# A change to a kernel

A Trainium2 kernel in Tile for eight cores. Each change is traced through the code before it is run; then its result is given, and at the end why.

## The inputs

From the reference program:

~~~python
kernel_name = 'mk_adj_preln_d4_adj_64_1af81e'
~~~

The reference program's inputs, by name, type and shape, before any split over the cores:

~~~text
x: bfloat16 [4096, 64]
adj: bfloat16 [4096, 4096]
L0_gnn_r: bfloat16 [1]
L0_gnn_w_att: bfloat16 [128, 1]
L0_gnn_b_att: bfloat16 [1]
L1_gnn_W: bfloat16 [128, 64]
L1_gnn_b: bfloat16 [64]
L2_gnn_W: bfloat16 [2, 128, 64]
L3_gnn_weight: bfloat16 [64, 64]
L3_gnn_bias: bfloat16 [64]
~~~

## The kernel

This version passes the check below.

~~~python
import contextlib
import concourse.bass as bass
from concourse import mybir
from concourse.masks import make_identity
F32 = mybir.dt.float32
BF = mybir.dt.bfloat16
I16 = mybir.dt.int16
ALU = mybir.AluOpType
AF = mybir.ActivationFunctionType
AX = mybir.AxisListType.X
GROUPS = [list(range(8))]
K = 84
BIG = 1.0e9
TMAX = 0.9999998807907104
ATMAX2 = 16.635532333438686
YMIN = 1.0e-7
FLOOR = 5.0e-8
DSC = 2.0 ** -40
LDSC = 13.862943611198906
def input_shard_spec():
    rows = (("core_a", "core_b", "hbm"), None)
    return {"adj": rows, "x": rows}
def kernel(tc, ins, outs):
    nc = tc.nc
    x, adj = ins["x"], ins["adj"]
    out = outs[0]
    V, A, G, PE = nc.vector, nc.scalar, nc.gpsimd, nc.tensor
    def load_table(set_id):
        A.add_instruction(mybir.InstLoadActFuncSet(
            name=nc.get_next_instruction_name(), engine=mybir.EngineType.Activation,
            ins=[], outs=[], act_func_set_id=set_id))
    with tc.sbuf_pool(name="cst", bufs=1) as cst, tc.sbuf_pool(name="wrk", bufs=2) as wrk, \
            contextlib.ExitStack() as es, \
            tc.manual_schedule(engines={mybir.EngineType.Activation, mybir.EngineType.PE}):
        stp = es.enter_context(tc.sbuf_pool(name="stp", bufs=1))
        def ct(shape, dt, name):
            return cst.tile(shape, dt, name=name)
        def bc(ap, n=4, d=64):
            return ap.unsqueeze(2).broadcast_to([128, n, d])
        xo = ct([128, 4, 64], BF, "xo")
        nc.sync.dma_start(out=xo[:], in_=x.rearrange("(s p) d -> p s d", p=128))
        rb = ct([128, 1], BF, "rb")
        nc.scalar.dma_start(out=rb[:], in_=ins["L0_gnn_r"][:].partition_broadcast(128))
        wat = ct([128, 128], BF, "wat")
        nc.scalar.dma_start(out=wat[:], in_=ins["L0_gnn_w_att"][:, 0].partition_broadcast(128))
        bb = ct([128, 1], BF, "bb")
        nc.sync.dma_start(out=bb[:], in_=ins["L0_gnn_b_att"][:].partition_broadcast(128))
        load_table(6)
        idn = ct([128, 128], BF, "idn")
        make_identity(nc, idn[:])
        epsv = ct([128, 1], F32, "epsv")
        V.memset(epsv[:], 1e-5)
        lnb = ct([128, 1], F32, "lnb")
        V.memset(lnb[:], 1.0e-30)
        yb = ct([128, 1], F32, "yb")
        V.memset(yb[:], -LDSC)
        def s4(name):
            return ct([128, 4], F32, name)
        def s1(name):
            return ct([128, 1], F32, name)
        rf = s1("rf")
        V.tensor_copy(out=rf[:], in_=rb[:])
        bf = s1("bf")
        V.tensor_copy(out=bf[:], in_=bb[:])
        c = s1("c")
        V.tensor_tensor(out=c[:], in0=rf[:], in1=rf[:], op=ALU.mult)
        V.reciprocal(out=c[:], in_=c[:])
        nc_ = s1("nc_")
        V.tensor_scalar(out=nc_[:], in0=c[:], scalar1=-1.0, scalar2=None, op0=ALU.mult)
        c2 = s1("c2")
        V.tensor_scalar(out=c2[:], in0=c[:], scalar1=2.0, scalar2=None, op0=ALU.mult)
        rabs = s1("rabs")
        V.scalar_tensor_tensor(out=rabs[:], in0=rf[:], scalar=-1.0, in1=rf[:], op0=ALU.mult, op1=ALU.max)
        sc = s1("sc")
        V.reciprocal(out=sc[:], in_=rabs[:])
        lsc = s1("lsc")
        A.activation(out=lsc[:], in_=sc[:], func=AF.Ln)
        nlsc = s1("nlsc")
        V.tensor_scalar(out=nlsc[:], in0=lsc[:], scalar1=-1.0, scalar2=None, op0=ALU.mult)
        lmx = s1("lmx")
        V.tensor_scalar(out=lmx[:], in0=rabs[:], scalar1=1.0 - 0.004, scalar2=None, op0=ALU.mult)
        A.activation(out=lmx[:], in_=lmx[:], func=AF.Ln)
        JT = ct([128, 8, 512], BF, "JT")
        V.memset(JT[:], 0.0)
        IT = ct([128, 4, 512], BF, "IT")
        V.memset(IT[:], 0.0)
        jn = stp.tile([128, 4, K], BF, name="jn")
        G.memset(jn[:], 0.0)
        G.memset(jn[:, :, 76:79], 1.0)
        gn32 = ct([128, 4, 34], F32, "gn")
        G.memset(gn32[:], 0.0)
        gn = gn32[:].bitcast(BF)
        IN = stp.tile([128, 4, 4, K], BF, name="IN")
        G.memset(IN[:], 0.0)
        G.memset(IN[:, 3, :, 81:84], 1.0)
        sm = s4("sm")
        V.tensor_reduce(out=sm[:], in_=xo[:], axis=AX, op=ALU.add)
        V.tensor_scalar(out=sm[:], in0=sm[:], scalar1=-1.0 / 64, scalar2=None, op0=ALU.mult)
        xc = stp.tile([128, 4, 64], F32, name="xc")
        V.tensor_tensor(out=xc[:], in0=xo[:], in1=bc(sm[:]), op=ALU.add)
        sq = stp.tile([128, 4, 64], F32, name="sq")
        V.tensor_tensor(out=sq[:], in0=xc[:], in1=xc[:], op=ALU.mult)
        s2 = s4("s2")
        V.tensor_reduce(out=s2[:], in_=sq[:], axis=AX, op=ALU.add)
        A.activation(out=s2[:], in_=s2[:], func=AF.Ln, scale=1.0 / 64, bias=epsv[:])
        rstd = s4("rstd")
        A.activation(out=rstd[:], in_=s2[:], func=AF.Exp, scale=-0.5)
        h = gn[:, :, 0:64]
        V.scalar_tensor_tensor(out=h, in0=xc[:], scalar=0.0, in1=bc(rstd[:]), op0=ALU.max, op1=ALU.mult)
        V.tensor_tensor(out=sq[:], in0=h, in1=h, op=ALU.mult)
        ybb = ct([128, 4, 3], F32, "ybb")
        y2 = ybb[:, :, 0]
        V.tensor_reduce(out=ybb[:, :, 0:1], in_=sq[:], axis=AX, op=ALU.add)
        G.tensor_copy(out=jn[:, :, 0:64], in_=h)
        ly = s4("ly")
        V.tensor_scalar(out=ly[:], in0=y2, scalar1=1e-15, scalar2=None, op0=ALU.max)
        A.activation(out=ly[:], in_=ly[:], func=AF.Ln)
        nn = s4("nn")
        A.activation(out=nn[:], in_=ly[:], func=AF.Exp, scale=0.5)
        tau = s4("tau")
        A.activation(out=tau[:], in_=ly[:], func=AF.Exp, scale=-0.5)
        bj = s4("bj")
        V.tensor_scalar(out=bj[:], in0=y2, scalar1=nc_[:], scalar2=1.0, op0=ALU.mult, op1=ALU.add)
        sgn = ct([128, 4, 2], F32, "sgn")
        pos, neg = sgn[:, :, 0], sgn[:, :, 1]
        V.tensor_scalar(out=pos, in0=bj[:], scalar1=0.0, scalar2=None, op0=ALU.is_ge)
        V.tensor_scalar(out=neg, in0=bj[:], scalar1=0.0, scalar2=None, op0=ALU.is_lt)
        babs = s4("babs")
        V.scalar_tensor_tensor(out=babs[:], in0=bj[:], scalar=-1.0, in1=bj[:], op0=ALU.mult, op1=ALU.max)
        V.tensor_scalar(out=babs[:], in0=babs[:], scalar1=FLOOR, scalar2=None, op0=ALU.max)
        V.tensor_scalar(out=nn[:], in0=nn[:], scalar1=sc[:], scalar2=TMAX, op0=ALU.mult, op1=ALU.min)
        lp = s4("lp")
        A.activation(out=lp[:], in_=nn[:], func=AF.Ln, bias=1.0)
        lm = s4("lm")
        A.activation(out=lm[:], in_=nn[:], func=AF.Ln, scale=-1.0, bias=1.0)
        load_table(2)
        rbabs = gn32[:, :, 33]
        V.reciprocal(out=rbabs, in_=babs[:])
        g1 = s4("g1")
        V.tensor_scalar(out=g1[:], in0=y2, scalar1=c[:], scalar2=1.0, op0=ALU.mult, op1=ALU.add)
        V.tensor_copy(out=gn[:, :, 64], in_=g1[:])
        V.tensor_tensor(out=gn[:, :, 65], in0=g1[:], in1=gn[:, :, 64], op=ALU.subtract)
        pr = stp.tile([128, 2, 4, 64], BF, name="pr")
        lr = ct([128, 2, 4], F32, "lr")
        for a in range(2):
            V.tensor_tensor(out=pr[:, a], in0=h, in1=wat[:, 64 * a:64 * a + 64].unsqueeze(1).broadcast_to([128, 4, 64]), op=ALU.mult)
        V.tensor_reduce(out=lr[:], in_=pr[:], axis=AX, op=ALU.add)
        V.tensor_tensor(out=ybb[:, :, 1:3], in0=sgn[:], in1=bc(babs[:], 4, 2), op=ALU.mult)
        def split3(E, src, dst, cols, n, tag):
            a, m, l = cols
            r = ct([128, 4, n], F32, "sp" + tag)
            E.tensor_copy(out=dst[:, :, a:a + n], in_=src)
            E.tensor_tensor(out=r[:], in0=src, in1=dst[:, :, a:a + n], op=ALU.subtract)
            E.tensor_copy(out=dst[:, :, m:m + n], in_=r[:])
            E.tensor_tensor(out=dst[:, :, l:l + n], in0=r[:], in1=dst[:, :, m:m + n], op=ALU.subtract)
        split3(V, ybb[:], jn, (64, 67, 70), 3, "y")
        V.tensor_copy(out=jn[:, :, 73:75], in_=jn[:, :, 64:65].broadcast_to([128, 4, 2]))
        V.tensor_copy(out=jn[:, :, 75:76], in_=jn[:, :, 67:68])
        V.tensor_copy(out=jn[:, :, 79:81], in_=sgn[:])
        V.tensor_tensor(out=lp[:], in0=lp[:], in1=lm[:], op=ALU.subtract)
        V.tensor_scalar(out=lp[:], in0=lp[:], scalar1=rabs[:], scalar2=0.5, op0=ALU.mult, op1=ALU.mult)
        V.tensor_tensor(out=tau[:], in0=tau[:], in1=lp[:], op=ALU.mult)
        V.tensor_tensor(out=lr[:], in0=lr[:], in1=tau[:].unsqueeze(1).broadcast_to([128, 2, 4]), op=ALU.mult)
        split3(V, lr[:, 1, :].unsqueeze(2), jn, (81, 82, 83), 1, "r")
        jt = stp.tile([K, 512], BF, name="jt")
        GN32 = ct([128, 8, 4, 34], F32, "GN")
        GN = GN32[:].bitcast(BF)
        adjT = ct([128, 32, 512], BF, "adjT")
        with tc.psum_pool(name="pst", bufs=1) as pst:
            pt = pst.tile([K, 4, 128], BF, name="pt")
            for s in range(4):
                PE.transpose(pt[:, s, :], jn[:, s, :], idn[:])
            V.tensor_copy(out=jt[:], in_=pt[:].rearrange("p a b -> p (a b)"))
            with tc.collective(replica_groups=GROUPS, shared_outs=[GN32[:], JT[0:K]], sems=2) as cc:
                rg, ra = cc.sems
                cc.remote_dma_broadcast_einops(GN32[:].rearrange("p r s f -> p r (s f)"), gn32[:].rearrange("p s f -> p (s f)"),
                                               remote_sem=rg, repeat="R p f -> S p R f")
                cc.remote_dma_broadcast_einops(JT[0:K], jt[:], remote_sem=ra, repeat="R p f -> S p R f")
                cc.wait_inc(rg, 16, acquire=[GN32[:]])
                cc.wait_inc(ra, 16, acquire=[JT[0:K]])
            G.tensor_tensor(out=jt[0:1, 0:8], in0=GN[0:1, :, 0, 0], in1=JT[0:1, :, 0], op=ALU.add)
            G.tensor_copy(out=gn[0:1, 0, 0:1], in_=jn[0:1, 0, 0:1])
            G.tensor_tensor(out=adjT[0:1, 0:32:4, 0], in0=jt[0:1, 0:8], in1=gn[0:1, 0, 0:1].broadcast_to([1, 8]), op=ALU.add)
            for q in range(8):
                nc.sync.dma_start_transpose(out=adjT[:, 4 * q:4 * q + 4, :], in_=adj[:, 512 * q:512 * q + 512])
            lown = s4("lown")
            V.tensor_scalar(out=lown[:], in0=lr[:, 0, :], scalar1=bf[:], scalar2=None, op0=ALU.add)
            split3(V, lown[:].unsqueeze(2), IN[:, 3, :, :], (76, 77, 78), 1, "l")
            kap = s4("kap")
            V.tensor_scalar(out=kap[:], in0=rbabs, scalar1=c[:], scalar2=None, op0=ALU.mult)
            km2 = s4("km2")
            V.tensor_scalar(out=km2[:], in0=kap[:], scalar1=-2.0, scalar2=None, op0=ALU.mult)
            hs = stp.tile([128, 4, 64], F32, name="hs")
            V.tensor_tensor(out=hs[:], in0=jn[:, :, 0:64], in1=bc(km2[:]), op=ALU.mult)
            V.tensor_copy(out=IN[:, 0, :, 0:64], in_=hs[:])
            V.tensor_tensor(out=IN[:, 1, :, 0:64], in0=hs[:], in1=IN[:, 0, :, 0:64], op=ALU.subtract)
            split3(V, kap[:].unsqueeze(2), IN[:, 0, :, :], (64, 73, 74), 1, "k")
            V.tensor_copy(out=IN[:, 0, :, 67:68], in_=IN[:, 0, :, 64:65])
            V.tensor_copy(out=IN[:, 0, :, 70:71], in_=IN[:, 0, :, 64:65])
            V.tensor_copy(out=IN[:, 0, :, 75:76], in_=IN[:, 0, :, 73:74])
            kx = s4("kx")
            V.tensor_tensor(out=kx[:], in0=kap[:], in1=y2, op=ALU.mult)
            split3(V, kx[:].unsqueeze(2), IN[:, 0, :, :], (76, 77, 78), 1, "x")
            V.tensor_scalar(out=IN[:, 0, :, 65:72:3], in0=neg.unsqueeze(2).broadcast_to([128, 4, 3]), scalar1=-1.0, scalar2=None, op0=ALU.mult)
            V.tensor_scalar(out=IN[:, 0, :, 66:73:3], in0=pos.unsqueeze(2).broadcast_to([128, 4, 3]), scalar1=-1.0, scalar2=None, op0=ALU.mult)
            V.tensor_scalar(out=IN[:, 2, :, 79], in0=neg, scalar1=BIG, scalar2=None, op0=ALU.mult)
            V.tensor_scalar(out=IN[:, 2, :, 80], in0=pos, scalar1=BIG, scalar2=None, op0=ALU.mult)
            for q in (3, 0, 1, 2):
                pi = pst.tile([K, 4, 128], BF, name="pi%d" % q)
                for s in range(4):
                    PE.transpose(pi[:, s, :], IN[:, q, s, :], idn[:])
                A.activation(out=IT[0:K, q, :], in_=pi[:].rearrange("p a b -> p (a b)"), func=AF.Copy)
        idn2 = ct([128, 128], BF, "idn2")
        G.tensor_scalar(out=idn2[:], in0=idn[:], scalar1=2.0, scalar2=None, op0=ALU.mult)
        onec = ct([128, 1], BF, "onec")
        G.memset(onec[:], 1.0)
        tri = ct([128, 128], BF, "tri")
        car = ct([128, 32], BF, "car")
        wbias = ct([128, 1], F32, "wbias")
        G.memset(wbias[:], 12800.0 - 32768.0)
        G.memset(tri[:], 0.0)
        G.affine_select(out=tri[:], in_=tri[:], compare_op=ALU.is_ge, fill=-128.0, base=0, pattern=[[1, 128]], channel_multiplier=-1)
        G.affine_select(out=tri[:], in_=tri[:], compare_op=ALU.not_equal, fill=32768.0, base=0, pattern=[[1, 128]], channel_multiplier=-1)
        G.memset(car[:], 0.0)
        G.affine_select(out=car[0:32, :], in_=car[0:32, :], compare_op=ALU.is_ge, fill=-128.0, base=0, pattern=[[1, 32]], channel_multiplier=-1)
        w1 = ct([64, 2, 64], BF, "w1")
        nc.scalar.dma_start(out=w1[:], in_=ins["L1_gnn_W"].rearrange("(a d) f -> d a f", a=2))
        w2 = ct([64, 2, 2, 64], BF, "w2")
        nc.scalar.dma_start(out=w2[:], in_=ins["L2_gnn_W"].rearrange("h (a d) f -> d h a f", a=2))
        w3 = ct([64, 64], BF, "w3")
        nc.scalar.dma_start(out=w3[:], in_=ins["L3_gnn_weight"][:, :])
        b1b = ct([128, 64], BF, "b1b")
        nc.scalar.dma_start(out=b1b[:], in_=ins["L1_gnn_b"][:].partition_broadcast(128))
        b3b = ct([128, 64], BF, "b3b")
        nc.scalar.dma_start(out=b3b[:], in_=ins["L3_gnn_bias"][:].partition_broadcast(128))
        es.close()
        lat = es.enter_context(tc.sbuf_pool(name="lat", bufs=1))
        bpool = lat
        B = lat.tile([128, 32, 512], BF, name="B")
        blk_es = contextlib.ExitStack()
        blk = blk_es.enter_context(tc.sbuf_pool(name="blk", bufs=3))
        blw = blk_es.enter_context(tc.sbuf_pool(name="blw", bufs=8))
        v = ct([128, 4, 66], F32, "v")
        NQ = 16
        AHEAD = 8
        with tc.manual_schedule(engines={mybir.EngineType.DVE, mybir.EngineType.Pool}), \
                tc.psum_pool(name="psu", bufs=3) as psu, tc.psum_pool(name="psz", bufs=2) as psz, \
                tc.psum_pool(name="psv", bufs=1) as psv:
            va = psv.tile([128, 4, 128], F32, name="va")
            st = [dict() for _ in range(NQ)]
            def rs_of(q, u):
                t = 2 * q + u
                return t // 4, t % 4
            def jts(q, u):
                r, s = rs_of(q, u)
                return JT[:, r, 128 * s:128 * s + 128]
            def rbs(q, u):
                r, s = rs_of(q, u)
                return GN32[:, r, s, 33:34]
            def Bq(q):
                return B[:, 2 * q:2 * q + 2, :].rearrange("p a b -> p (a b)")
            def sigma(q):
                px = psz.tile([128, 2, 512], F32, name="pz")
                for u in range(2):
                    PE.matmul(px[:, u, :], jts(q, u), IT[:, 3, :], start=True, stop=True)
                A.activation(out=Bq(q), in_=px[:].rearrange("p a b -> p (a b)"), func=AF.Sigmoid)
            def mask(q):
                G.tensor_tensor(out=Bq(q), in0=Bq(q), in1=adjT[:, 2 * q:2 * q + 2, :].rearrange("p a b -> p (a b)"), op=ALU.mult)
            def dist(q, act, pool):
                wb = blw.tile([128, 1024], BF, name="wb")
                D = blw.tile([128, 1024], BF, name="D")
                for u in range(2):
                    pu = psu.tile([128, 512], F32, name="pu")
                    PE.matmul(pu[:], jts(q, u), IT[:, 0, :], start=True, stop=False)
                    PE.matmul(pu[:], jts(q, u), IT[:, 1, :], start=False, stop=True)
                    sl = slice(512 * u, 512 * u + 512)
                    if act and u == 1:
                        A.activation(out=wb[:, sl], in_=pu[:], func=AF.Abs, scale=rbs(q, u))
                    else:
                        V.tensor_scalar(out=wb[:, sl], in0=pu[:], scalar1=rbs(q, u), scalar2=YMIN, op0=ALU.mult, op1=ALU.max)
                V.tensor_scalar(out=D[:], in0=wb[:], scalar1=1.0, scalar2=None, op0=ALU.add)
                (G if pool else V).tensor_tensor(out=D[:], in0=D[:], in1=wb[:], op=ALU.mult)
                st[q].update(wb=wb, D=D)
            def rootd(q):
                lD = blk.tile([128, 1024], F32, name="lD", bufs=2)
                A.activation(out=lD[:], in_=st[q]["D"][:], func=AF.Ln, scale=DSC, bias=lnb[:])
                Y = blk.tile([128, 1024], BF, name="Y")
                A.activation(out=Y[:], in_=lD[:], func=AF.Exp, scale=-0.5, bias=yb[:])
                st[q]["Y"] = Y
            def zsum(q):
                P = st[q]["D"]
                V.tensor_tensor(out=P[:], in0=P[:], in1=st[q]["Y"][:], op=ALU.mult)
                pz = psz.tile([128, 2, 512], F32, name="pz")
                wb = st[q]["wb"]
                for u in range(2):
                    PE.matmul(pz[:, u, :], idn2[:], wb[:, 512 * u:512 * u + 512], start=True, stop=False)
                    PE.matmul(pz[:, u, :], jts(q, u), IT[:, 2, :], start=False, stop=False)
                for u in range(2):
                    PE.matmul(pz[:, u, :], idn2[:], P[:, 512 * u:512 * u + 512], start=False, stop=True)
                st[q]["pz"] = pz
            def logz(q):
                Lg = blk.tile([128, 1024], BF, name="Lg")
                A.activation(out=Lg[:], in_=st[q]["pz"][:].rearrange("p a b -> p (a b)"), func=AF.Ln, bias=1.0)
                st[q]["Lg"] = Lg
            def weigh(q):
                Lg, Y = st[q]["Lg"], st[q]["Y"]
                for u in range(2):
                    sl = slice(512 * u, 512 * u + 512)
                    V.tensor_scalar(out=Lg[:, sl], in0=Lg[:, sl], scalar1=ATMAX2, scalar2=rbs(q, u), op0=ALU.min, op1=ALU.mult)
                V.tensor_tensor(out=Lg[:], in0=Lg[:], in1=Y[:], op=ALU.mult)
                V.tensor_tensor(out=Lg[:], in0=Lg[:], in1=Bq(q), op=ALU.mult)
            def agg(q):
                W = st[q]["Lg"]
                for u in range(2):
                    t = 2 * q + u
                    for s in range(4):
                        PE.matmul(va[:, s, 0:66], W[:, 512 * u + 128 * s:512 * u + 128 * s + 128], GN[:, t // 4, t % 4, 0:66],
                                  start=(t == 0 and s == 0), stop=(t == 31), skip_group_check=True)
            def nonzero(q):
                V.tensor_scalar(out=Bq(q), in0=adjT[:, 2 * q:2 * q + 2, :].rearrange("p a b -> p (a b)"), scalar1=0.0, scalar2=None, op0=ALU.not_equal)
            def count(q):
                for u in range(2):
                    t = 2 * q + u
                    for s in range(4):
                        PE.matmul(va[:, s, 66 + t:67 + t], B[:, t, 128 * s:128 * s + 128], onec[:], start=False, stop=True, skip_group_check=True)
            MA = 12
            for q in range(NQ):
                sigma(q)
                if q < AHEAD:
                    dist(q, False, False)
                if q < MA:
                    mask(q)
            load_table(6)
            for k in range(NQ + 5):
                if k < NQ:
                    rootd(k)
                if 0 <= k - 1 < NQ:
                    zsum(k - 1)
                if 0 <= k - 2 < NQ:
                    logz(k - 2)
                if AHEAD <= k - 1 + AHEAD < NQ:
                    dist(k - 1 + AHEAD, True, True)
                if k % 2 == 1 and MA + k // 2 < NQ:
                    mask(MA + k // 2)
                if 0 <= k - 2 < NQ:
                    weigh(k - 2)
                if 0 <= k - 3 < NQ:
                    agg(k - 3)
                    nonzero(k - 3)
                if 0 <= k - 5 < NQ:
                    count(k - 5)
            V.tensor_copy(out=v[:], in_=va[:, :, 0:66])
            cnt = ct([128, 4, 32], BF, "cnt")
            V.tensor_copy(out=cnt[:], in_=va[:, :, 66:98])
        blk_es.close()
        late = es.enter_context(tc.sbuf_pool(name="late", bufs=1))
        Wt = B
        pa = es.enter_context(tc.psum_pool(name="pa", bufs=1))
        psx = es.enter_context(tc.psum_pool(name="psx", bufs=3))
        cT = ct([128, 512], BF, "cT")
        G.memset(cT[:], 0.0)
        def counts():
            pc = psx.tile([32, 4, 128], BF, name="pw")
            for s in range(4):
                PE.transpose(pc[:, s, :], cnt[:, s, :], idn[:])
            A.activation(out=cT[0:32, :], in_=pc[:].rearrange("p a b -> p (a b)"), func=AF.Copy)
        wnext = [0]
        def weights(n):
            for t in range(wnext[0], min(32, wnext[0] + n)):
                pw = psx.tile([128, 512], F32, name="pw")
                PE.matmul(pw[:], tri[:], Wt[:, t, :], start=True, stop=False)
                PE.matmul(pw[:], car[:, t:t + 1].broadcast_to([128, 128]), cT[:], start=False, stop=True)
                A.activation(out=Wt[:, t, :].bitcast(I16), in_=pw[:], func=AF.Relu, bias=wbias[:])
            wnext[0] = min(32, wnext[0] + n)
        def big(name, dt=F32):
            return wrk.tile([128, 4, 64], dt, name=name)
        def w4(name):
            return wrk.tile([128, 4], F32, name=name)
        def rowsum(dst, a, b):
            t = big("rs")
            V.tensor_tensor(out=t[:], in0=a, in1=b, op=ALU.mult)
            V.tensor_reduce(out=dst, in_=t[:], axis=AX, op=ALU.add)
        def powr(dst, src, e, scale=1.0, bias=0.0):
            t = w4("lnt")
            A.activation(out=t[:], in_=src, func=AF.Ln, scale=scale, bias=bias)
            A.activation(out=dst, in_=t[:], func=AF.Exp, scale=e)
        acl = s4("acl")
        V.tensor_scalar(out=acl[:], in0=bj[:], scalar1=1e-15, scalar2=None, op0=ALU.max)
        racl = s4("racl")
        V.reciprocal(out=racl[:], in_=acl[:])
        gi = s4("gi")
        V.scalar_tensor_tensor(out=gi[:], in0=acl[:], scalar=0.5, in1=rbabs, op0=ALU.mult, op1=ALU.mult)
        cB = s4("cB")
        V.tensor_tensor(out=cB[:], in0=bj[:], in1=gi[:], op=ALU.mult)
        cx2 = s4("cx2")
        V.tensor_scalar(out=cx2[:], in0=y2, scalar1=c[:], scalar2=None, op0=ALU.mult)
        sox = s4("sox")
        V.tensor_reduce(out=sox[:], in_=xo[:], axis=AX, op=ALU.add)
        counts()
        weights(2)
        hv = w4("hv")
        rowsum(hv[:], h, v[:, :, 0:64])
        sv = w4("sv")
        V.tensor_tensor(out=sv[:], in0=v[:, :, 64], in1=v[:, :, 65], op=ALU.add)
        t1 = big("t1")
        G.tensor_tensor(out=t1[:], in0=v[:, :, 0:64], in1=bc(cB[:]), op=ALU.mult)
        cA = w4("cA")
        V.scalar_tensor_tensor(out=cA[:], in0=hv[:], scalar=c2[:], in1=sv[:], op0=ALU.mult, op1=ALU.subtract)
        V.tensor_tensor(out=cA[:], in0=cA[:], in1=gi[:], op=ALU.mult)
        sup = big("sup")
        V.tensor_tensor(out=sup[:], in0=h, in1=bc(cA[:]), op=ALU.mult)
        V.tensor_tensor(out=sup[:], in0=sup[:], in1=t1[:], op=ALU.add)
        un2 = w4("un2")
        rowsum(un2[:], sup[:], sup[:])
        weights(2)
        lu = w4("lu")
        V.tensor_scalar(out=lu[:], in0=un2[:], scalar1=1e-15, scalar2=None, op0=ALU.max)
        A.activation(out=lu[:], in_=lu[:], func=AF.Ln)
        un = w4("un")
        A.activation(out=un[:], in_=lu[:], func=AF.Exp, scale=0.5, bias=lsc[:])
        uinv = w4("uinv")
        A.activation(out=uinv[:], in_=lu[:], func=AF.Exp, scale=-0.5, bias=nlsc[:])
        hsu = w4("hsu")
        rowsum(hsu[:], h, sup[:])
        th = w4("th")
        V.tensor_tensor(out=th[:], in0=un[:], in1=racl[:], op=ALU.mult)
        V.tensor_scalar(out=th[:], in0=th[:], scalar1=40.0, scalar2=None, op0=ALU.min)
        A.activation(out=th[:], in_=th[:], func=AF.Exp, scale=2.0)
        V.tensor_scalar(out=un[:], in0=th[:], scalar1=1.0, scalar2=None, op0=ALU.add)
        V.reciprocal(out=un[:], in_=un[:])
        V.scalar_tensor_tensor(out=th[:], in0=th[:], scalar=-1.0, in1=un[:], op0=ALU.add, op1=ALU.mult)
        weights(4)
        sf = w4("sf")
        V.tensor_tensor(out=sf[:], in0=th[:], in1=uinv[:], op=ALU.mult)
        n1 = w4("n1")
        V.scalar_tensor_tensor(out=n1[:], in0=hsu[:], scalar=c2[:], in1=sf[:], op0=ALU.mult, op1=ALU.mult)
        ys = w4("ys")
        V.tensor_tensor(out=ys[:], in0=un2[:], in1=sf[:], op=ALU.mult)
        V.scalar_tensor_tensor(out=ys[:], in0=ys[:], scalar=c[:], in1=sf[:], op0=ALU.mult, op1=ALU.mult)
        V.tensor_scalar(out=n1[:], in0=n1[:], scalar1=1.0, scalar2=None, op0=ALU.add)
        dn = w4("dn")
        V.tensor_tensor(out=dn[:], in0=cx2[:], in1=ys[:], op=ALU.mult)
        V.tensor_tensor(out=dn[:], in0=dn[:], in1=n1[:], op=ALU.add)
        V.tensor_scalar(out=dn[:], in0=dn[:], scalar1=1e-15, scalar2=None, op0=ALU.max)
        V.reciprocal(out=dn[:], in_=dn[:])
        V.tensor_tensor(out=n1[:], in0=n1[:], in1=ys[:], op=ALU.add)
        V.tensor_tensor(out=n1[:], in0=n1[:], in1=dn[:], op=ALU.mult)
        n2 = w4("n2")
        V.tensor_tensor(out=n2[:], in0=bj[:], in1=sf[:], op=ALU.mult)
        V.tensor_tensor(out=n2[:], in0=n2[:], in1=dn[:], op=ALU.mult)
        o0 = big("o0")
        t2 = big("t2")
        V.tensor_tensor(out=o0[:], in0=h, in1=bc(n1[:]), op=ALU.mult)
        V.tensor_tensor(out=t2[:], in0=sup[:], in1=bc(n2[:]), op=ALU.mult)
        V.tensor_tensor(out=o0[:], in0=o0[:], in1=t2[:], op=ALU.add)
        on = w4("on")
        rowsum(on[:], o0[:], o0[:])
        V.tensor_scalar(out=on[:], in0=on[:], scalar1=1e-15, scalar2=None, op0=ALU.max)
        A.activation(out=on[:], in_=on[:], func=AF.Ln)
        A.activation(out=on[:], in_=on[:], func=AF.Exp, scale=-0.5, bias=lmx[:])
        so = w4("so")
        V.tensor_reduce(out=so[:], in_=o0[:], axis=AX, op=ALU.add)
        V.tensor_scalar(out=on[:], in0=on[:], scalar1=1.0, scalar2=None, op0=ALU.min)
        weights(3)
        xr = ct([128, 4, 64], F32, "xr")
        V.tensor_tensor(out=o0[:], in0=o0[:], in1=bc(on[:]), op=ALU.mult)
        V.tensor_tensor(out=xr[:], in0=o0[:], in1=xo[:], op=ALU.add)
        V.tensor_tensor(out=so[:], in0=so[:], in1=on[:], op=ALU.mult)
        V.tensor_tensor(out=so[:], in0=so[:], in1=sox[:], op=ALU.add)
        ev = [[late.tile([128, 8, 2, 66 if i == 0 else 64], BF, name="ev%d%d" % (i, k)) for k in range(2)] for i in range(2)]
        evf = late.tile([128, 8, 2, 2, 64], BF, name="evf")
        if True:
            def stats(src, total=None):
                m = w4("lnm")
                if total is None:
                    V.tensor_reduce(out=m[:], in_=src, axis=AX, op=ALU.add)
                V.tensor_scalar(out=m[:], in0=m[:] if total is None else total, scalar1=-1.0 / 64, scalar2=None, op0=ALU.mult)
                xcb = big("xcb", BF)
                V.tensor_tensor(out=xcb[:], in0=src, in1=bc(m[:]), op=ALU.add)
                va_ = w4("lnv")
                rowsum(va_[:], xcb[:], xcb[:])
                rs = w4("lnr")
                powr(rs[:], va_[:], -0.5, scale=1.0 / 64, bias=epsv[:])
                return xcb, rs
            def transposed(hb, relu):
                ph = pa.tile([64, 4, 128], BF, name="ph")
                for s in range(4):
                    PE.transpose(ph[:, s, :], hb[:, s, :], idn[:])
                hT = wrk.tile([64, 4, 128], BF, name="hT")
                if relu:
                    V.tensor_scalar(out=hT[:], in0=ph[:], scalar1=0.0, scalar2=None, op0=ALU.max)
                else:
                    V.tensor_copy(out=hT[:], in_=ph[:])
                return hT
            def project(hT, w, n):
                py = pa.tile([128, 4, n], F32, name="py", padded_shape=[128, 4, 128])
                for s in range(4):
                    PE.matmul(py[:, s, :], hT[:, s, :], w, start=True, stop=True, skip_group_check=True)
                return py
            def evac(dst, src, rs):
                if rs is None:
                    V.tensor_copy(out=dst, in_=src)
                else:
                    V.tensor_tensor(out=dst, in0=src, in1=bc(rs[:]), op=ALU.mult)
            def gather(bufs, mine, n):
                with tc.collective(replica_groups=GROUPS, shared_outs=[bufs[0][:], bufs[1][:]], sems=2) as cc:
                    for k in range(2):
                        cc.remote_dma_broadcast_einops(bufs[k][:].rearrange("p r s f -> p r (s f)"),
                                                       mine[:, 2 * k:2 * k + 2, :].rearrange("p s f -> p (s f)"),
                                                       remote_sem=cc.sems[k], repeat="R p f -> S p R f")
                    for k in range(2):
                        cc.wait_inc(cc.sems[k], 16, acquire=[bufs[k][:]])
            def aggregate(bufs, adjm, own, n):
                pz = pa.tile([128, 4, n], F32, name="pz", padded_shape=[128, 4, 128])
                first = True
                if own is not None:
                    for s in range(4):
                        PE.matmul(pz[:, s, :], idn[:], own[:, s, :], start=first, stop=False, skip_group_check=True)
                        first = False
                for k in range(2):
                    for r in range(8):
                        for a in range(2):
                            t = 4 * r + 2 * k + a
                            for s in range(4):
                                PE.matmul(pz[:, s, :], adjm[:, t, 128 * s:128 * s + 128], bufs[k][:, r, a, :],
                                          start=first, stop=(k == 1 and r == 7 and a == 1), skip_group_check=True)
                                first = False
                return pz
            xcb, rs = stats(xr[:], so[:])
            hT = transposed(xcb, True)
            py = project(hT, w1[:].rearrange("d a f -> d (a f)"), 128)
            mine = wrk.tile([128, 4, 66], BF, name="mine1")
            G.memset(mine[:, :, 64:66], 1.0)
            evac(mine[:, :, 0:64], py[:, :, 64:128], rs)
            gather(ev[0], mine, 66)
            weights(5)
            c1 = big("c1")
            V.tensor_tensor(out=c1[:], in0=py[:, :, 0:64], in1=bc(rs[:]), op=ALU.mult)
            V.tensor_tensor(out=c1[:], in0=c1[:], in1=b1b[:].unsqueeze(1).broadcast_to([128, 4, 64]), op=ALU.add)
            pz = aggregate(ev[0], adjT, mine, 66)
            weights(5)
            deg = w4("deg")
            V.tensor_scalar(out=deg[:], in0=pz[:, :, 64], scalar1=1.0, scalar2=None, op0=ALU.max)
            V.reciprocal(out=deg[:], in_=deg[:])
            z = big("z")
            V.tensor_tensor(out=z[:], in0=pz[:, :, 0:64], in1=bc(deg[:]), op=ALU.mult)
            V.tensor_tensor(out=z[:], in0=z[:], in1=c1[:], op=ALU.add)
            V.tensor_scalar(out=z[:], in0=z[:], scalar1=0.0, scalar2=None, op0=ALU.max)
            zn = w4("zn")
            rowsum(zn[:], z[:], z[:])
            V.tensor_scalar(out=zn[:], in0=zn[:], scalar1=1e-24, scalar2=None, op0=ALU.max)
            powr(zn[:], zn[:], -0.5)
            V.tensor_tensor(out=z[:], in0=z[:], in1=bc(zn[:]), op=ALU.mult)
            V.tensor_tensor(out=xr[:], in0=xr[:], in1=z[:], op=ALU.add)
            xcb, rs = stats(xr[:])
            load_table(0)
            hT = transposed(xcb, True)
            for hop in range(2):
                py = project(hT, w2[:, hop, :, :].rearrange("d a f -> d (a f)"), 128)
                mine = big("mine", BF)
                evac(mine[:], py[:, :, 0:64], rs if hop == 0 else None)
                gather(ev[1], mine, 64)
                weights(4)
                own = big("own", BF)
                evac(own[:], py[:, :, 64:128], rs if hop == 0 else None)
                pz = aggregate(ev[1], adjT, own, 64)
                if hop == 0:
                    hb = big("hb", BF)
                    A.activation(out=hb[:], in_=pz[:], func=AF.Tanh)
                    hT = transposed(hb, False)
                else:
                    A.activation(out=z[:], in_=pz[:], func=AF.Tanh)
                    load_table(6)
            V.tensor_tensor(out=xr[:], in0=xr[:], in1=z[:], op=ALU.add)
            weights(4)
            xcb, rs = stats(xr[:])
            hT = transposed(xcb, True)
            py = project(hT, w3[:, :], 64)
            mine = big("mine", BF)
            evac(mine[:], py[:], rs)
            gather(ev[1], mine, 64)
            V.tensor_tensor(out=xr[:], in0=xr[:], in1=b3b[:].unsqueeze(1).broadcast_to([128, 4, 64]), op=ALU.add)
            weights(32)
            pz = aggregate(ev[1], Wt, None, 64)
            fin = wrk.tile([128, 4, 64], BF, name="fin")
            V.scalar_tensor_tensor(out=fin[:], in0=pz[:], scalar=float(2 ** 27), in1=xr[:], op0=ALU.mult, op1=ALU.add)
            with tc.collective(replica_groups=GROUPS, shared_outs=[evf[:]], sems=1) as cc:
                (recv,) = cc.sems
                cc.remote_dma_broadcast_einops(evf[:].rearrange("p r a s f -> p r (a s f)"), fin[:].rearrange("p a b -> p (a b)"),
                                               remote_sem=recv, repeat="R p f -> S p R f")
                cc.wait_inc(recv, 16, acquire=[evf[:]])
            nc.sync.dma_start(out=out[:, :].rearrange("(r s p) d -> p r s d", s=4, p=128),
                              in_=evf[:].rearrange("p r a s d -> p r (a s) d"))
~~~

## The check

Each version is built for the chip and then run in the instruction-level simulator with its race detector on. The run must end, and the outputs must be finite and agree with the reference within bounds. A version can fail by a data race, a semaphore race, a deadlock, NaN or inf, wrong values, a read of memory that it has not written, or a refusal by the build. The simulator fills memory that was never written with NaN and refuses most reads of bytes that still belong to an earlier tile. Tile gives a tile its slot at its first write; tiles of one tag take their slots in the order in which the code first writes them, while other ready work may be reordered; a deadlock over slots is found when the kernel is built.

## Change 1, to the kernel above

~~~diff
--- before.py
+++ after.py
@@ -239,10 +239,10 @@
         B = lat.tile([128, 32, 512], BF, name="B")
         blk_es = contextlib.ExitStack()
         blk = blk_es.enter_context(tc.sbuf_pool(name="blk", bufs=3))
-        blw = blk_es.enter_context(tc.sbuf_pool(name="blw", bufs=8))
+        blw = blk_es.enter_context(tc.sbuf_pool(name="blw", bufs=13))
         v = ct([128, 4, 66], F32, "v")
         NQ = 16
-        AHEAD = 8
+        AHEAD = 11
         with tc.manual_schedule(engines={mybir.EngineType.DVE, mybir.EngineType.Pool}), \
                 tc.psum_pool(name="psu", bufs=3) as psu, tc.psum_pool(name="psz", bufs=2) as psz, \
                 tc.psum_pool(name="psv", bufs=1) as psv:
@@ -266,15 +266,20 @@
                 A.activation(out=Bq(q), in_=px[:].rearrange("p a b -> p (a b)"), func=AF.Sigmoid)
             def mask(q):
                 G.tensor_tensor(out=Bq(q), in0=Bq(q), in1=adjT[:, 2 * q:2 * q + 2, :].rearrange("p a b -> p (a b)"), op=ALU.mult)
+            def dist_pe(q):
+                st[q]["pu"] = []
+                for u in range(2):
+                    pu = psu.tile([128, 512], F32, name="pu")
+                    PE.matmul(pu[:], jts(q, u), IT[:, 0, :], start=True, stop=False)
+                    PE.matmul(pu[:], jts(q, u), IT[:, 1, :], start=False, stop=True)
+                    st[q]["pu"].append(pu)
             def dist(q, act, pool):
                 wb = blw.tile([128, 1024], BF, name="wb")
                 D = blw.tile([128, 1024], BF, name="D")
                 for u in range(2):
-                    pu = psu.tile([128, 512], F32, name="pu")
-                    PE.matmul(pu[:], jts(q, u), IT[:, 0, :], start=True, stop=False)
-                    PE.matmul(pu[:], jts(q, u), IT[:, 1, :], start=False, stop=True)
+                    pu = st[q]["pu"][u]
                     sl = slice(512 * u, 512 * u + 512)
-                    if act and u == 1:
+                    if act and u == 0:
                         A.activation(out=wb[:, sl], in_=pu[:], func=AF.Abs, scale=rbs(q, u))
                     else:
                         V.tensor_scalar(out=wb[:, sl], in0=pu[:], scalar1=rbs(q, u), scalar2=YMIN, op0=ALU.mult, op1=ALU.max)
@@ -284,12 +289,14 @@
             def rootd(q):
                 lD = blk.tile([128, 1024], F32, name="lD", bufs=2)
                 A.activation(out=lD[:], in_=st[q]["D"][:], func=AF.Ln, scale=DSC, bias=lnb[:])
-                Y = blk.tile([128, 1024], BF, name="Y")
+                Y = blk.tile([128, 1024], BF, name="Y", bufs=5)
                 A.activation(out=Y[:], in_=lD[:], func=AF.Exp, scale=-0.5, bias=yb[:])
                 st[q]["Y"] = Y
+            def prod(q):
+                P = st[q]["D"]
+                V.tensor_tensor(out=P[:], in0=P[:], in1=st[q]["Y"][:], op=ALU.mult)
             def zsum(q):
                 P = st[q]["D"]
-                V.tensor_tensor(out=P[:], in0=P[:], in1=st[q]["Y"][:], op=ALU.mult)
                 pz = psz.tile([128, 2, 512], F32, name="pz")
                 wb = st[q]["wb"]
                 for u in range(2):
@@ -324,31 +331,38 @@
                     for s in range(4):
                         PE.matmul(va[:, s, 66 + t:67 + t], B[:, t, 128 * s:128 * s + 128], onec[:], start=False, stop=True, skip_group_check=True)
             MA = 12
+            dist_pe(0)
             for q in range(NQ):
                 sigma(q)
                 if q < AHEAD:
-                    dist(q, False, False)
+                    dist(q, q % 2 == 1, q < 2)
+                    dist_pe(q + 1)
                 if q < MA:
                     mask(q)
             load_table(6)
-            for k in range(NQ + 5):
+            for k in range(NQ + 6):
+                d = AHEAD + k
+                if d < NQ:
+                    dist(d, k % 2 == 0, True)
                 if k < NQ:
                     rootd(k)
                 if 0 <= k - 1 < NQ:
-                    zsum(k - 1)
+                    prod(k - 1)
                 if 0 <= k - 2 < NQ:
                     logz(k - 2)
-                if AHEAD <= k - 1 + AHEAD < NQ:
-                    dist(k - 1 + AHEAD, True, True)
+                if 0 <= k - 4 < NQ:
+                    agg(k - 4)
+                    nonzero(k - 4)
+                if 0 <= k - 3 < NQ:
+                    weigh(k - 3)
+                if 0 <= k - 5 < NQ:
+                    count(k - 5)
+                if 0 <= k - 1 < NQ:
+                    zsum(k - 1)
+                if d + 1 < NQ:
+                    dist_pe(d + 1)
                 if k % 2 == 1 and MA + k // 2 < NQ:
                     mask(MA + k // 2)
-                if 0 <= k - 2 < NQ:
-                    weigh(k - 2)
-                if 0 <= k - 3 < NQ:
-                    agg(k - 3)
-                    nonzero(k - 3)
-                if 0 <= k - 5 < NQ:
-                    count(k - 5)
             V.tensor_copy(out=v[:], in_=va[:, :, 0:66])
             cnt = ct([128, 4, 32], BF, "cnt")
             V.tensor_copy(out=cnt[:], in_=va[:, :, 66:98])
~~~

### Trace

1. The diff in order.
   - Pool `blw` goes from 8 to 13 slots for tags `wb` and `D`. `AHEAD` goes from 8 to 11.
   - The two `pu` matmuls of `dist` move into `dist_pe(q)`, with the tiles kept in `st[q]["pu"]`. The Abs half moves from `u == 1` to `u == 0`.
   - Tag `Y` gets 5 slots instead of 3. The multiply `P = D * Y` moves out of `zsum` into `prod`.
   - The first loop gains `dist_pe(0)` before it, `dist(q, q % 2 == 1, q < 2)` and `dist_pe(q + 1)`.
   - The second loop runs `NQ + 6` trips. `weigh` moves to k-3, `agg` and `nonzero` to k-4, and `count` stays at k-5. `zsum` and `dist_pe` go near the end of a trip.

2. Space. A slot of `wb` or `D` is 1024 × 2 = 2048 bytes per partition.
   - `blw` is 13 × 4096 = 53248 bytes, where it was 32768.
   - `blk` is `lD` 8192, `Y` 5 × 2048 = 10240 and `Lg` 6144, so 24576. `B` is 32768.
   - `cst` is about 58 KB: `adjT` 32768, `JT` 8192, `GN` 4352, `IT` 4096, the rest small. `wrk` is about 24 KB over two slots.
   - The sum is near 193000 bytes. The Trainium skill's SBUF page gives about 208 KiB usable, 212992 bytes. Roughly 20 KB remain, so an exact sum is not needed.
   - PSUM is unchanged: `psu` 3 banks, `psz` 2 × 2, `psv` 1, together 8.

3. Does every `dist(q)` find its `pu`? `dist_pe(0)` runs before the loop. Trips 0 to 10 issue `dist_pe(1)` to `dist_pe(11)`. In the second loop, k=0 consumes 11 and issues 12 by `if d + 1 < NQ`. At k=4, d=15 is consumed and 16 is not issued. Each q from 0 to 15 is produced once and consumed once. `st[q].update(wb=wb, D=D)` leaves the key `pu` alone.

4. Can three `pu` slots block under manual order?
   - `dist_pe(0)` takes slots 0 and 1. `dist_pe(1)` takes slot 2, then slot 0, which waits for the `u=0` reader of `dist(0)`, a Vector op that waits only on `dist_pe(0)`.
   - `dist_pe(2)` uses tiles 4 and 5. Tile 4 goes to slot 1, whose tile 1 was read by `dist(0)` at u=1. Tile 5 may have to wait for tile 2, which is read by `dist(1)` at u=0. That reader is the Abs on ScalarE.
   - That Abs stands behind Sigmoid(1), which needs the PE work of `sigma(1)`. On PE, `sigma(1)` precedes `dist_pe(2)`, so no cycle closes.
   - At k=0, suppose that tile 25 has to wait for tile 22. Tile 22's reader is the Abs of `dist(11)`, first on ScalarE in that trip after the table load. Its inputs were issued in the first loop.

5. Are 13 slots of `wb` and `D` enough? `dist(13)` at k=2 reuses the slots of q=0. Their last readers are the matmuls of `zsum(0)`, issued at k=1. Likewise 14 at k=3 follows `zsum(1)` at k=2, and 15 at k=4 follows `zsum(2)` at k=3. All the readers come earlier in program order, and they do not depend on the new tiles. PE at the end of k=1 holds `zsum(0)`, then `dist_pe(13)`, which needs only `dist(12)` readers of the same trip. That closes the slot question.

6. `Y`, `Lg` and `pz` lifetimes.
   - `Y(j)` is written at trip j and last read by `weigh(j)` at j+3. `Y(j+5)` is written at j+5, so five slots suffice.
   - `Lg(j)` is written at j+2, weighed at j+3 and read by `agg(j)` at j+4. `Lg(j+3)` is written at j+5, after `agg(j)` is issued.
   - `pz(j)` is written by `zsum(j)` at j+1 and read by `logz(j)` at j+2. The write of `pz(j+2)` comes at j+3. At k=1 the old `px` tiles of `sigma` have long been read.

7. Does any reader now precede its writer?
   - `rootd(k)` reads `D(k)`, made in the first loop for k ≤ 10 and at trip k-11 for 11 to 15. In a middle trip, k=11, `D(11)` dates from k=0.
   - `prod(k-1)` overwrites `D(k-1)` after the `Ln` of trip k-1. The engines differ, so the order comes from Tile's dependency tracking of that tile. `zsum(k-1)` comes later in the same trip.
   - `agg(k-4)` stands before `weigh(k-3)` but reads `Lg(k-4)`, weighed in the previous trip.
   - `nonzero(k-4)` overwrites `Bq(k-4)` after that same `weigh(k-4)`. `count(k-5)` reads what `nonzero` wrote one trip earlier.
   - Last trips: `agg(15)` at k=19 and `count(15)` at k=20. Trip k=21 does nothing. No work is cut off.

8. Masks. Pool masks 0 to 11 in the first loop, then 12, 13, 14 and 15 at k=1, 3, 5 and 7. `weigh(12)` is at k=15, well after. Pool's extra multiplies for q=0 and 1 read SBUF tiles only, the same operand kinds as the later pool multiplies.

9. Accumulation in `va`. The first write is `agg(0)` at k=4 with `start=True` at t=0, s=0. `count(0)` follows at k=5. The PSUM page says a matmul without the first flag overwrites where the bit is clear and adds where it is set. The single clear therefore still precedes every column, and `count` columns 66 to 97 are each written once per s. TensorE matmuls complete in program order, so the reordering of `agg` before `count` is harmless.

10. Abs now runs in the first loop under `load_table(2)`. Could that set lack it? Per the ScalarE page, cheap functions, abs among them, appear in every shipped set as filler, so the Abs is served beside Sigmoid. `rbs(q, u)` is a [128,1] fp32 scale, as before.

11. Could the missing `YMIN` floor on Abs produce an infinity or a wrong sum? Odd q at u=0 gives t = 2 mod 4, so the diagonal of s=2 passes through Abs on every core.
    - With wb=0, D=0 and `lnb` keeps the argument at 1e-30. Y is then about 1e15 × 2^-20, near 1e9, finite in bf16. P is 0, and `Lg` is 0 where the BIG term is absent, so W is 0.
    - The self term cancels in `sup` for any W: bj·h + (2c·y2 − 1 − c·y2)·h = 0.
    - A small negative rounding becomes a small positive value with finite W near 2. The old code had the same exposure on odd t from 17 to 31.

12. Weighing: no space fault, cycle, unwritten read or lost trip was found. The riskiest new access is the early `dist_pe(q + 1)` on three `pu` banks. It is closed by its place after `dist(q, q % 2 == 1, q < 2)`, which issues every reader of the reused slots. The remaining doubt is the numerics of Abs on these diagonal tiles. The forecast is a pass.

Verdict before the run: it passes the check (chance of passing: 89 in 100).

### Result

The version passed the check.

## Why change 1 passed

A near version deadlocked:

~~~text
concourse.bass_interp.DeadlockException: Deadlock detected!
Tile D_599 (needed by I-602, InstTensorScalarPtr from kernel.py::286) is waiting for a slot of tag 'D' (without tag= or offset=, a tile's tag is its name) of pool 'blw' (bufs=12); all of that tag's slots are held by D_378, D_395, D_412, D_429, D_446, D_463, D_480, D_497, D_514, D_531, D_548, D_583.
If the tiles on a line above must be live at the same time, raise bufs= for their tag or give some of them another tag.
Core 0, ins I-603, InstTensorTensor from kernel.py::287 deadlocked waiting for instruction I-602, InstTensorScalarPtr from kernel.py::286 to complete in instruction I-603
[cut]
~~~

From that version to this one:

~~~diff
--- before.py
+++ after.py
@@ -240,5 +240,5 @@
         blk_es = contextlib.ExitStack()
         blk = blk_es.enter_context(tc.sbuf_pool(name="blk", bufs=3))
-        blw = blk_es.enter_context(tc.sbuf_pool(name="blw", bufs=12))
+        blw = blk_es.enter_context(tc.sbuf_pool(name="blw", bufs=13))
         v = ct([128, 4, 66], F32, "v")
         NQ = 16
~~~

The place most likely to break is the `D` slot count against Vector's order. The first loop writes `D` for q = 0 to 10 (`AHEAD = 11`), `dist(11)` at k=0 adds one, and `dist(12)` at k=1 needs a thirteenth. That trip runs `dist(d, ...)` before `prod(k - 1)` and `zsum(k - 1)`, the users that free `D(0)`. The line that holds is `bufs=13`.

The near version differs only there, with 12. Its message lists twelve holders: eleven from D_378 to D_548 at an even step of 17, one for each first-loop `dist`, and D_583. Tiles of one tag are first written in code order, so they are q = 0 to 11. D_599 is then q = 12, and I-602 is `V.tensor_scalar(out=D[:], ...)`. DVE is under `manual_schedule`, so `prod(0)` stands behind I-602. I-602 waits for the P matmuls of `zsum(0)`, and they wait for `prod(0)`.

`wb` is likely not named because the `wb` matmuls of `zsum(0)` need no `prod` and free that slot.

With 13, `dist(13)` at k=2 takes `D(0)`'s slot after `prod(0)` and `zsum(0)` of k=1. The rule, from the code and the message: a tag needs slots for every tile written before the code order reaches the first release, where that release needs an op that stands behind the writes on an engine kept in code order, as `prod(0)` does on DVE.

On a chip. No chip run of this version is shown, and a pass in the simulator leaves that open.

The trace in hindsight. The forecast was right. Step 5 decided it by placing the first reuse at `dist(13)`; it did not say that `dist(12)` at k=1 takes the last free slot.

Step 5 is false in "needs only `dist(12)` readers of the same trip": `dist_pe(13)` makes tiles 26 and 27, which replace a tile of `dist(11)` (k=0) and tile 24 (`dist(12)`, u=0). Step 12 repeats it with "issues every reader of the reused slots"; one is read by `dist(q - 1)`. Both readers are still issued earlier. Step 4's "waits only on `dist_pe(0)`" leaves out `scalar1=rbs(q, u)`, which reads the gathered `GN32`; that arrival depends on no `pu` slot. Step 9's "the reordering of `agg` before `count`" is wrong: `agg` stood before `count` in a trip before the change too, and what changed is that `count(q)` now precedes `agg(q + 2)`. Its conclusion stands.

Step 11's "finite W near 2" omits the factors `rbs(q, u)` and `Bq(q)`. Step 10 infers the content of set 2, which is not printed. The pass settles the Abs numerics and the space estimate for this check.

To carry over. When a producer is moved ahead of the consumer that frees its tag's slots, on an engine kept in code order, count the tiles first written before the first release and compare with `bufs`.
